# A change to a kernel

A Trainium2 kernel in raw Bass. Each change is traced through the code before it is run; then its result is given, and at the end why.

## The inputs

The reference program's inputs, by name, type and shape:

~~~text
L0_attn_hidden: float32 [4, 512, 256]
L0_attn_time_decay: float32 [256]
L0_attn_time_first: float32 [256]
L0_attn_time_mix_key: float32 [1, 1, 256]
L0_attn_time_mix_value: float32 [1, 1, 256]
L0_attn_time_mix_receptance: float32 [1, 1, 256]
L0_attn_Wk: float32 [256, 256]
L0_attn_Wv: float32 [256, 256]
L0_attn_Wr: float32 [256, 256]
L0_attn_Wo: float32 [256, 256]
L0_ffn_w_router: float32 [16, 256]
L0_ffn_w_gate: float32 [16, 256, 256]
L0_ffn_w_up: float32 [16, 256, 256]
L0_ffn_w_down: float32 [16, 256, 256]
~~~

## The kernel

This version passes the check below. Parts that the changes do not touch are left out, as marked.

~~~python
import concourse.bass as bass
from concourse import mybir
from contextlib import ExitStack
BATCH, SEQ, D = 4, 512, 256
E, TOPK = 16, 4
P = 128
C = D // P
TOK = BATCH * SEQ
T = TOK // P
TB = SEQ // P
ROWS = TOK * TOPK
UNIT = 2 * P
NEED = ROWS // UNIT
FIRST = NEED + 1
BLOCKS = -(-(E - 2) // 2)
NP = FIRST + 2 * BLOCKS
NT = 2 * NP
HALF = NEED // (BATCH * C)
LN_EPS = 1e-5
NEG_INF = -1e38
assert NEED % 2 == 0 and HALF == 4 and C == 2
def rwkv_times_moe(nc, x_in, vec_in, wkT_in, wvT_in, wrT_in, woT_in, wrouT_in, wgu_in, wd_in, out):
    f32, i32 = mybir.dt.float32, mybir.dt.int32
    f16 = mybir.dt.float16
    ALU = mybir.AluOpType
    ACT = mybir.ActivationFunctionType
    X = mybir.AxisListType.X
    xn_rows = nc.dram_tensor("xn_rows", [TOK, D], f32, kind="Internal").ap()
    y_rows = nc.dram_tensor("y_rows", [ROWS, D], f32, kind="Internal").ap()
    x_v = x_in.rearrange("b (t p) d -> p b t d", p=P)
    out_order = lambda a: a.rearrange("b (t p) d -> p (b t) d", p=P)
    out_v = out_order(out)
    xn_v = xn_rows.rearrange("(b t p) d -> p b t d", p=P, t=TB)
    y_v = y_rows.rearrange("(s t p) d -> p t s d", p=P, t=T)
    ctx = ExitStack()
    with ctx:
        def sb(name, shape, dt=f32):
            return ctx.enter_context(nc.sbuf_tensor(name, shape, dt))
        def sem(name):
            return ctx.enter_context(nc.semaphore(name))
        wdn = sb("wdn", [P, C, E, D])
        rows = sb("rows", [P, TOPK * T * D])
        y4 = rows[:, :].rearrange("p (s t n) -> p t s n", t=T, s=TOPK)
# ... lines 44 to 54 left out
        used = sb("used", [1, 6], i32)
        slot_done = sb("slot_done", [1, 2 * (TOPK - 1)], i32)
        coef4 = sb("coef4", [P, T, TOPK])
        XG = 4
        LAG = 6
        e_idx = sb("e_idx", [P, 2 * LAG], i32)
        XNT = C * BATCH * (SEQ + 1)
        MIXN = C * SEQ
        arena = sb("arena", [P, XNT + 6 * MIXN + 3 * C * D])
        at = [0]
        def carve(n):
            at[0] += n
            return arena[:, at[0] - n:at[0]]
# ... lines 68 to 75 left out
        hT = carve(2 * C * UNIT).rearrange("p (b h t) -> p b h t", b=2, h=C)
        ysb = carve(2 * 2 * D).rearrange("p (b j n) -> p b j n", b=2, j=2)
# ... lines 78 to 85 left out
        acc = arena[:, wkv_at:wkv_at + T * D].rearrange("p (t n) -> p t n", t=T)
# ... lines 87 to 90 left out
        LATE = 7 * D - P // 2
# ... lines 92 to 94 left out
        def scratch(*shape):
            n = 1
            for s in shape:
                n *= s
            v = scr_of[0][:, scr_at[0]:scr_at[0] + n]
            scr_at[0] += n
            assert scr_at[0] <= scr_end[0]
            if len(shape) == 1:
                return v
            names = "abc"[:len(shape)]
            return v.rearrange(f"p ({' '.join(names)}) -> p {' '.join(names)}", **dict(zip(names, shape)))
# ... lines 106 to 116 left out
        before, ones = (scratch(P // 2).bitcast(f16) for _ in range(2))
# ... lines 118 to 133 left out
        tend = scratch(E)
        dve_slots = lambda t: 2 + t % 2
        RING = 4
        ohA = sb("ohA", [P, RING, TOPK, NT], f16)
        ohB = sb("ohB", [P, RING, TOPK, P], f16)
        late_prod, eqs = (mix[0][w].rearrange("p c (u n) -> p (c u) n", n=TOPK * E) for w in range(2))
        wsel, coef = (mix[0][2][:, 0, n * T * E:(n + 1) * T * E].rearrange("p (t n) -> p t n", t=T) for n in range(2))
        flat_ohA = ohA[:, :, :, :].rearrange("p r s n -> p (r s n)").bitcast(f32)
        signed, token, odd, high = (flat_ohA[:, n * NT:(n + 1) * NT] for n in range(4))
        xre = [kT[:, n % C, (n // C) * SEQ:(n // C + 1) * SEQ].rearrange("p (t n) -> p t n", n=D) for n in range(T // 2)]
        ps = ctx.enter_context(nc.psum_tensor("ps", [P, 8, 512], f32))
        B_XT, B_G, B_HT, B_Y, B_R = 0, 1, 5, 6, 7
        XT_BANK, Y_BANK = [B_XT, B_HT], [B_Y, B_R]
        XN_BANK = [(B_XT, B_Y), (B_HT, B_G + 3)]
        S_BANK = [B_G, B_G + 1, B_G + 2, B_G + 3, B_XT, B_HT, B_R, B_Y]
        FRONT, BACK = range(5), range(5, T // 2)
        logits = ps[:, B_R, 0:T * E].rearrange("p (t e) -> p t e", t=T)
        LG_BANK = [B_G, B_G + 1, B_G, B_G + 2]
        prefix = ps[:, B_Y, 0:(T + 1) * E].rearrange("p (t e) -> p t e", t=T + 1)
        totals = prefix[:, T, :]
        table = [ps[:, B_HT, 0:NT], ps[:, B_XT, 0:NT]]
        x_in_s = [sem(f"x_in{b}") for b in range(BATCH)]
        route_in, proj_in, wo_in = sem("route_in"), sem("proj_in"), sem("wo_in")
        wgu_loaded, wdn_in = [sem(f"wgu_loaded{i}") for i in range(2)], sem("wdn_in")
        xn_stored = sem("xn_stored")
        consts = sem("consts")
        N_CONSTS = 13
        var_ready, rstd_ready, nbias_ready = sem("var_ready"), sem("rstd_ready"), sem("nbias_ready")
        lg_psum, lg_ready, lg_copied = sem("lg_psum"), sem("lg_ready"), sem("lg_copied")
        unmix_ready, shift_ready = sem("unmix_ready"), sem("shift_ready")
        scaled_ready, half_ready, back_ready = sem("scaled_ready"), sem("half_ready"), sem("back_ready")
        xn_ready = [sem(f"xn_ready{b}") for b in range(BATCH)]
        xnt_psum, xnt_ready = sem("xnt_psum"), sem("xnt_ready")
        zcol = sem("zcol")
        mix_ready = sem("mix_ready")
        decay_ready = sem("decay_ready")
        proj_psum, proj_out = sem("proj_psum"), sem("proj_out")
        logits_ready, z_ready, ez_ready = sem("logits_ready"), sem("z_ready"), sem("ez_ready")
        sel_ready, count_ready = sem("sel_ready"), sem("count_ready")
        digits_ready = sem("digits_ready")
        ohA_ready, ohB_ready, oh_used = sem("ohA_ready"), sem("ohB_ready"), sem("oh_used")
        slots_known, weights_ready = sem("slots_known"), sem("weights_ready")
        ended_ready, ended_psum, experts_ready = sem("ended_ready"), sem("ended_psum"), sem("experts_ready")
        index_ready, dst_ready = sem("index_ready"), sem("dst_ready")
        pool_turn, ei_ready = sem("pool_turn"), sem("ei_ready")
        xg_in = [sem(f"xg_in{i}") for i in range(XG)]
        y_out = [sem(f"y_out{i}") for i in range(2)]
        xt_psum, xt_ready = sem("xt_psum"), sem("xt_ready")
        gate_psum, up_psum, sg_ready, h_ready = sem("gate_psum"), sem("up_psum"), sem("sg_ready"), sem("h_ready")
        y_psum, y_ready = sem("y_psum"), sem("y_ready")
        args_ready, exps_ready = sem("args_ready"), sem("exps_ready")
        wkv_ready = sem("wkv_ready")
        dve_step, pool_step = sem("dve_step"), sem("pool_step")
        y_in = [sem(f"y_in{i}") for i in range(TOPK - 1)]
        y_last_in = [sem(f"y_last_in{i}") for i in range(T // 2)]
        xre_in = sem("xre_in")
        acc_ready, silu_ready, s_psum, ffn_times_s, res_ready = (
            sem("acc_ready"), sem("silu_ready"), sem("s_psum"), sem("ffn_times_s"), sem("res_ready"))
        out_stored = sem("out_stored")
        def wait(eng, s, value):
            if not isinstance(value, int) or value > 0:
                eng.wait_ge(s, value)
        def units_used(eng):
            return (eng.value_load(used[0:1, 0:1], min_val=NEED // 2, max_val=NP // 2),
                    eng.value_load(used[0:1, 1:2], min_val=FIRST - LAG, max_val=NP - LAG))
        def optional(eng, blocks, body):
            def level(k):
                if k < BLOCKS:
                    with eng.If(blocks > NEED // 2 + k):
                        body(FIRST + 2 * k)
                        body(FIRST + 2 * k + 1)
                        level(k + 1)
            level(0)
        block = ctx.enter_context(nc.Block())
        @block.sync
        def _(sp):
            for b in range(BATCH):
                sp.dma_start(x_sb[:, b * TB:(b + 1) * TB, :], x_v[:, b]).then_inc(x_in_s[b], 16)
            sp.dma_start(woT[:, :, :], woT_in.rearrange("(c p) n -> p c n", p=P)).then_inc(wo_in, 16)
            for b in range(BATCH):
                sp.wait_ge(xn_ready[b], TB)
                sp.dma_start(xn_v[:, b], x_sb[:, b * TB:(b + 1) * TB, :]).then_inc(xn_stored, 16)
            sp.dma_start(wdn[:, :, :, :].rearrange("p c e n -> p (c e n)"), wd_in).then_inc(wdn_in, 16)
            sp.wait_ge(slots_known, 3)
            def reload(b):
                sp.wait_ge(wkv_ready, C * (b + 1))
                for n in range(C * b, C * (b + 1)):
                    sp.dma_start(xre[n], out_order(x_in)[:, 2 * n:2 * n + 2, :]).then_inc(xre_in, 16)
            for b in range(BATCH - 1):
                reload(b)
            counts = [sp.value_load(slot_done[0:1, n:n + 1], min_val=1, max_val=32 * (NP // 2 + 1))
                      for n in range(2 * (TOPK - 1))]
            units = sp.value_load(used[0:1, 1:2], min_val=FIRST - LAG, max_val=NP - LAG) + LAG
            scattered = [sp.value_load(used[0:1, 3 + par:4 + par], min_val=32 * (NEED // 2), max_val=32 * (NP // 2 + 1))
                         for par in range(2)]
            for s in range(TOPK - 1):
                if s == TOPK - 2:
                    reload(BATCH - 1)
                for par in range(2):
                    sp.wait_ge(y_out[par], counts[2 * s + par])
                sp.dma_start(y4[:, :, s, :], y_v[:, :, s, :]).then_inc(y_in[s], 16)
            sp.wait_ge(y_psum, units)
            for par in range(2):
                sp.wait_ge(y_out[par], scattered[par])
            for n in range(T // 2):
                sp.dma_start(y4[:, 2 * n:2 * n + 2, TOPK - 1, :], y_v[:, 2 * n:2 * n + 2, TOPK - 1, :]).then_inc(y_last_in[n], 16)
            for n in range(T // 2):
                sp.wait_ge(res_ready, n + 1)
                sp.dma_start(out_v[:, 2 * n:2 * n + 2, :], acc[:, 2 * n:2 * n + 2, :]).then_inc(out_stored, 16)
            sp.wait_ge(out_stored, 16 * (T // 2))
        @block.gpsimd
        def _(pool):
            done = [0]
            def link(ins):
                done[0] += 1
                ins.then_inc(pool_step, 1)
                pool.wait_ge(pool_step, done[0])
            link(pool.memset(ident[:, :], 0.0))
            pool.affine_select(out=ident[:, :], in_=ident[:, :], compare_op=ALU.not_equal, fill=1.0,
# ... lines 253 to 281 left out
            pool.wait_ge(index_ready, 1)
            pool.wait_ge(xn_stored, 16 * BATCH)
            pool.wait_ge(mix_ready, 2 * 3)
            def wait_alone(s, value):
                wait(pool, s, value)
                if not isinstance(value, int):
                    pool.sem_inc(pool_turn, 1)
            def gather(i):
                wait(pool, xt_psum, i - XG + 1)
                for j in range(2):
                    pool.indirect_dma_start(out=xg[i % XG][:, j, :], out_offset=None, in_=xn_rows,
                                            in_offset=bass.IndirectOffsetOnAxis(ap=tok_idx[:, 2 * i + j:2 * i + j + 1], axis=0)
                                            ).then_inc(xg_in[i % XG], 16)
            def scatter(i, par, idx, n):
                wait_alone(y_ready, i + 1)
                for j in range(2):
                    pool.indirect_dma_start(out=y_rows, in_=ysb[:, par, j, :], in_offset=None,
                                            out_offset=bass.IndirectOffsetOnAxis(ap=idx[:, n + j:n + j + 1], axis=0),
                                            bounds_check=last_row, oob_is_err=False).then_inc(y_out[par], 16)
            last_row = pool.to_reg(ROWS - 1)
            def step(i):
                gather(i)
                if i == LAG:
                    pool.wait_ge(dst_ready, 1)
                if i >= LAG:
                    scatter(i - LAG, (i - LAG) % 2, dst_idx, 2 * (i - LAG))
            for i in range(FIRST):
                if i == 2:
                    pool.wait_ge(mix_ready, BATCH * 3)
                step(i)
            pool.wait_ge(slots_known, 3)
            blocks, low = units_used(pool)
            optional(pool, blocks, step)
            first = pool.value_load(used[0:1, 2:3], min_val=2 * (FIRST - LAG), max_val=2 * (NP - LAG))
            pool.tensor_copy(e_idx[:, :], dst_idx[:, bass.ds(first, 2 * LAG)]).then_inc(ei_ready, 1)
            pool.wait_ge(ei_ready, 1)
            for n in range(LAG):
                scatter(low + n, (FIRST - LAG + n) % 2, e_idx, 2 * n)
            def add(n, a, b, ready):
                pool.tensor_tensor(acc[:, 2 * n:2 * n + 2, :], a, b, ALU.add).then_inc(ready, 1)
            for n in BACK:
                tt = slice(2 * n, 2 * n + 2)
                pool.wait_ge(scaled_ready, n - BACK[0] + 1)
                add(n, y4[:, tt, 0, :], y4[:, tt, 1, :], half_ready)
            for n in BACK:
                tt = slice(2 * n, 2 * n + 2)
                pool.wait_ge(half_ready, n - BACK[0] + 1)
                pool.wait_ge(scaled_ready, len(BACK) + n - BACK[0] + 1)
                add(n, acc[:, tt, :], y4[:, tt, 2, :], back_ready)
            pool.wait_ge(xre_in, 16 * (T // 2))
            for n in range(T // 2):
                pool.wait_ge(ffn_times_s, n + 1)
                add(n, acc[:, 2 * n:2 * n + 2, :], xre[n], res_ready)
        @block.scalar
        def _(act):
            for dst, src in ((vec[:, :], vec_in), (wrou[:, :, :], wrouT_in.rearrange("(c p) n -> p c n", p=P))):
                act.dma_start(dst, src).then_inc(route_in, 16)
            for w, src in enumerate((wkT_in, wvT_in, wrT_in)):
                act.dma_start(wT[w], src.rearrange("(c p) n -> p c n", p=P)).then_inc(proj_in, 16)
            def load_expert(i):
                wait(act, up_psum, i - 1)
                expert = act.value_load(unit_expert[0:1, i:i + 1], min_val=0, max_val=E - 1)
                act.dma_start(wgu[:, i % 2].rearrange("p c n -> p (c n)"),
                              wgu_in[bass.ds(expert, 1)].rearrange("a p n -> p (a n)")).then_inc(wgu_loaded[i % 2], 16)
            def normalise(b):
                act.wait_ge(nbias_ready, b + 1)
                for t in range(b * TB, (b + 1) * TB):
                    nc.scalar.activation(x_sb[:, t, :], x_sb[:, t, :], ACT.Identity,
                                         bias=nbias[:, t:t + 1], scale=rstd[:, t:t + 1]).then_inc(xn_ready[b], 1)
            def evac_xnt(b):
                for c in range(C):
                    act.wait_ge(xnt_psum, C * b + c + 1)
                    nc.scalar.copy(xnT[:, c, b, 1:SEQ + 1], ps[:, XN_BANK[b % 2][c], :]).then_inc(xnt_ready, 1)
            def shifted(b, w):
                act.wait_ge(xnt_ready, C * (b + 1))
                if b == 0:
                    act.wait_ge(zcol, 1)
                    act.wait_ge(unmix_ready, 1)
                if b >= 2:
                    act.wait_ge(proj_psum, ((b - 2) * 3 + w + 1) * C)
                for c in range(C):
                    ins = nc.scalar.activation(mix[b % 2][w][:, c, :], xnT[:, c, b, 0:SEQ], ACT.Copy,
                                               scale=unmix[:, w * C + c:w * C + c + 1])
                ins.then_inc(shift_ready, 1)
# ... lines 366 to 379 left out
            for b in range(BATCH):
                for w in range(3):
                    for c in range(C):
# ... lines 383 to 386 left out
                        if w == 2 and n < 3 * C:
                            act.wait_ge(xn_stored, 16 * BATCH)
                        if w == 2:
                            nc.scalar.activation(dst, src, ACT.Sigmoid).then_inc(proj_out, 1)
                        else:
                            nc.scalar.copy(dst, src).then_inc(proj_out, 1)
                    if b == 0 and w == 0:
                        act.wait_ge(z_ready, 1)
# ... lines 395 to 397 left out
                    if b == 2 and w == 2:
                        act.wait_ge(experts_ready, 1)
                        load_expert(0)
                        load_expert(1)
            def next_expert(i, blocks=None):
                if i < FIRST:
                    load_expert(i)
                else:
                    with act.If(blocks > NEED // 2 + (i - FIRST) // 2):
                        load_expert(i)
            def evac_x(i):
                act.wait_ge(xt_psum, i + 1)
                wait(act, up_psum, i - 1)
                nc.scalar.copy(xTg[:, i % 2].rearrange("p c t -> p (c t)"), ps[:, XT_BANK[i % 2], :]).then_inc(xt_ready, 1)
            def silu(i, par):
                act.wait_ge(gate_psum, i + 1)
                wait(act, h_ready, i - 1)
                nc.scalar.activation(sg[:, par], ps[:, B_G + 2 * par, :], ACT.Silu).then_inc(sg_ready, 1)
            def evac_y(i, par, scattered):
                act.wait_ge(y_psum, i + 1)
                wait(act, y_out[par], scattered)
                nc.scalar.copy(ysb[:, par].rearrange("p j n -> p (j n)"), ps[:, Y_BANK[par], :]).then_inc(y_ready, 1)
            def step(i, blocks=None):
                evac_x(i)
                if i > 0:
                    if i <= NEED and (i - 1) % HALF == 1:
                        piece = (i - 1) // HALF
                        act.wait_ge(args_ready, piece + 1)
                        nc.scalar.activation(args, args, ACT.Exp).then_inc(exps_ready, 1)
                    silu(i - 1, (i - 1) % 2)
                    if i + 1 < NP:
                        next_expert(i + 1, blocks)
                if i > 1:
                    evac_y(i - 2, i % 2, 32 * ((i - 2) // 2))
            for i in range(FIRST - 1):
                step(i)
            act.wait_ge(slots_known, 3)
            blocks, low = units_used(act)
            step(FIRST - 1, blocks)
            optional(act, blocks, lambda i: step(i, blocks))
            silu(low + LAG - 1, (FIRST - 1) % 2)
            evac_y(low + LAG - 2, FIRST % 2,
                   act.value_load(used[0:1, 5:6], min_val=32 * (NEED // 2 - 1), max_val=32 * (NP // 2)))
            evac_y(low + LAG - 1, (FIRST - 1) % 2,
                   act.value_load(used[0:1, 4:5], min_val=32 * (NEED // 2), max_val=32 * (NP // 2)))
            act.wait_ge(y_in[0], 16)
            act.wait_ge(y_in[1], 16)
            for slots in ((0, 1), (2,)):
                if slots == (2,):
                    act.wait_ge(y_in[2], 16)
                for n in BACK:
                    for t in (2 * n, 2 * n + 1):
                        for k in slots:
                            ins = nc.scalar.activation(y4[:, t, k, :], y4[:, t, k, :], ACT.Copy, scale=coef4[:, t, k:k + 1])
                    ins.then_inc(scaled_ready, 1)
            for n in range(T // 2):
                act.wait_ge(acc_ready, n + 1)
                tt = slice(2 * n, 2 * n + 2)
                nc.scalar.activation(acc[:, tt, :], acc[:, tt, :], ACT.Silu).then_inc(silu_ready, 1)
        @block.tensor
        def _(pe):
            def product(dst, lhsT, rhs):
                for c in range(C):
                    ins = nc.tensor.matmul(dst, lhsT(c), rhs(c), start=(c == 0), stop=(c == C - 1))
                return ins
            def transpose_xn(b):
                for c in range(C):
                    wait(pe, xnt_ready, C * (b - 2) + c + 1)
                    for t in range(TB):
                        if c == 0:
                            pe.wait_ge(xn_ready[b], t + 1)
                        ins = nc.tensor.transpose(ps[:, XN_BANK[b % 2][c], t * P:(t + 1) * P],
                                                  x_sb[:, b * TB + t, c * P:(c + 1) * P], ident[:, :])
                    ins.then_inc(xnt_psum, 1)
            def route(b):
                pe.wait_ge(xnt_ready, C * (b + 1))
                if b == 2:
                    pe.wait_ge(lg_ready, 1)
                product(ps[0:E, LG_BANK[b], :], lambda c: wrou[:, c, :], lambda c: xnT[:, c, b, 1:SEQ + 1]).then_inc(lg_psum, 1)
            def logits_back(b):
                pe.wait_ge(lg_ready, b + 1)
                if b > 0:
                    pe.wait_ge(lg_copied, b)
                for t in range(TB):
                    ins = nc.tensor.transpose(logits[:, b * TB + t, :], lgT[:, b, t * P:(t + 1) * P], ident[0:E, 0:E])
                ins.then_inc(logits_ready, 1)
# ... lines 484 to 496 left out
            pe.wait_ge(proj_in, 16 * 3)
            def project(b, between=lambda n: None):
                for w in range(3):
                    pe.wait_ge(mix_ready, b * 3 + w + 1)
                    for c in range(C):
                        n = (b * 3 + w) * C + c
                        wait(pe, proj_out, n - 3)
                        product(ps[:, B_G + n % 4, :], lambda h: wT[w][:, h, c * P:(c + 1) * P],
                                lambda h: mix[b % 2][w][:, h, :]).then_inc(proj_psum, 1)
                        between(w * C + c)
            def count_rows(b):
                pe.wait_ge(sel_ready, b + 1)
                for t in range(b * TB, (b + 1) * TB):
                    later = T - t
                    nc.tensor.matmul(prefix[:, t + 1:, :], ones, sel[:, t, :].unsqueeze(1).to_broadcast([P, later, E]),
                                     start=(t == 0), stop=False)
                    ins = nc.tensor.matmul(prefix[:, t, :], before, sel[:, t, :], start=False, stop=(t == T - 1))
                if b == BATCH - 1:
                    ins.then_inc(count_ready, 1)
            def between0(n):
                if n == 0:
                    logits_back(BATCH - 1)
                    count_rows(0)
                    count_rows(1)
                if n == 1:
                    count_rows(2)
                if n == 2:
                    count_rows(3)
            def count_ended():
                pe.wait_ge(ended_ready, 1)
                nc.tensor.matmul(ps[0:1, B_R, 0:NP], ones[0:E, 0:1], ended, start=True, stop=True).then_inc(ended_psum, 1)
            placed = [0]
            def place_rows(tiles):
                for t in range(placed[0], placed[0] + tiles):
                    pe.wait_ge(ohA_ready, t + 1)
                    pe.wait_ge(ohB_ready, t + 1)
                    for s in range(TOPK):
                        ins = nc.tensor.matmul(table[1 - s // 2], ohB[:, t % RING, s], ohA[:, t % RING, s],
                                               start=(t == 0 and s % 2 == 0), stop=(t == T - 1 and s % 2 == 1))
                    ins.then_inc(oh_used, 1)
                placed[0] += tiles
# ... lines 538 to 543 left out
            def transpose_x(i):
                pe.wait_ge(xg_in[i % XG], 32 * (i // XG + 1))
                wait(pe, xt_ready, i - 1)
                for c in range(C):
                    for j in range(2):
                        ins = nc.tensor.transpose(ps[:, XT_BANK[i % 2], (c * 2 + j) * P:(c * 2 + j + 1) * P],
                                                  xg[i % XG][:, j, c * P:(c + 1) * P], ident[:, :])
                ins.then_inc(xt_psum, 1)
            def gate_up(i, par, loads):
                pe.wait_ge(xt_ready, i + 1)
                pe.wait_ge(wgu_loaded[par], loads)
                for half, free, done in ((0, sg_ready, gate_psum), (1, h_ready, up_psum)):
                    wait(pe, free, i - 1)
                    for h in range(C):
                        at_n = half * D + h * P
                        ins = product(ps[:, B_G + 2 * par + half, h * UNIT:(h + 1) * UNIT],
                                      lambda c: wgu[:, par, c, at_n:at_n + P],
                                      lambda c: xTg[:, par, c, :])
                    ins.then_inc(done, 1)
            def down(i, par, expert):
                pe.wait_ge(h_ready, i + 1)
                wait(pe, y_ready, i - 1)
                for j in range(2):
                    ins = product(ps[:, Y_BANK[par], j * D:(j + 1) * D], lambda h: hT[:, par, h, j * P:(j + 1) * P],
                                  lambda h: wdn[:, h, bass.ds(expert, 1), :].rearrange("p a n -> p (a n)"))
                ins.then_inc(y_psum, 1)
            def expert_of(i):
                return pe.value_load(unit_expert[0:1, bass.ds(i, 1)], min_val=0, max_val=E - 1)
            def step(i):
                transpose_x(i)
                if i > 0:
                    gate_up(i - 1, (i - 1) % 2, 16 * ((i - 1) // 2 + 1))
                if i == 2:
                    pe.wait_ge(wdn_in, 16)
                if i > 1:
                    down(i - 2, i % 2, expert_of(i - 2))
            pe.wait_ge(experts_ready, 1)
            for i in range(FIRST):
                if i == 1:
                    pe.wait_ge(proj_out, BATCH * 3 * C)
                step(i)
            blocks, low = units_used(pe)
            optional(pe, blocks, step)
            gate_up(low + LAG - 1, (FIRST - 1) % 2, 16 * blocks + 16)
            down(low + LAG - 2, FIRST % 2, expert_of(low + LAG - 2))
            down(low + LAG - 1, (FIRST - 1) % 2, expert_of(low + LAG - 1))
            pe.wait_ge(wo_in, 16)
            pe.wait_ge(wkv_ready, C * BATCH)
            for n in range(T // 2):
                if S_BANK[n] == Y_BANK[FIRST % 2]:
                    pe.wait_ge(y_ready, low + LAG - 1)
                elif S_BANK[n] == Y_BANK[(FIRST - 1) % 2]:
                    pe.wait_ge(y_ready, low + LAG)
                for j in range(2):
                    t = 2 * n + j
                    ins = product(ps[:, S_BANK[n], j * D:(j + 1) * D], lambda c: rT[:, c, t * P:(t + 1) * P],
                                  lambda c: woT[:, c, :])
                ins.then_inc(s_psum, 1)
        @block.vector
        def _(dve):
            V = nc.vector
            done = [0]
            def link(ins):
                done[0] += 1
                ins.then_inc(dve_step, 1)
                dve.wait_ge(dve_step, done[0])
            def inner(a, n=E):
                return a.unsqueeze(2).to_broadcast([a.shape[0], a.shape[1], n])
# ... lines 612 to 629 left out
            for b in (2, 3):
                dve.wait_ge(var_ready, b + 1)
                dve.wait_ge(rstd_ready, b + 1)
                for t in range(b * TB, (b + 1) * TB):
                    ins = V.tensor_scalar(x_sb[:, t, :], x_sb[:, t, :], mv[:, t, 0:1], rstd[:, t:t + 1],
                                          ALU.subtract, ALU.mult)
                ins.then_inc(xn_ready[b], TB)
            def mixed(b, w):
                dve.wait_ge(shift_ready, b * 3 + w + 1)
                for c in range(C):
                    ins = V.scalar_tensor_tensor(out=mix[b % 2][w][:, c, :], in0=xnT[:, c, b, 1:SEQ + 1],
                                                 scalar=vec[:, (2 + w) * C + c:(2 + w) * C + c + 1],
                                                 in1=mix[b % 2][w][:, c, :], op0=ALU.mult, op1=ALU.add)
                ins.then_inc(mix_ready, 1)
            flat = lambda a: a.rearrange("p a b -> p (a b)")
            def evac_logits(b):
                dve.wait_ge(lg_psum, b + 1)
                V.tensor_copy(lgT[:, b, :], ps[0:E, LG_BANK[b], :]).then_inc(lg_ready, 1)
            def choose(b):
                tt = slice(b * TB, (b + 1) * TB)
                dve.wait_ge(logits_ready, b + 1)
                V.tensor_copy(lg[:, tt], logits[:, tt]).then_inc(lg_copied, 1)
                dve.wait_ge(lg_copied, b + 1)
                for t in range(b * TB, (b + 1) * TB):
# ... lines 654 to 661 left out
                link(V.scalar_tensor_tensor(out=eq[:, tt], in0=pre[:, tt], scalar=float(TOPK), in1=eq[:, tt],
                                            op0=ALU.is_le, op1=ALU.mult))
                V.tensor_tensor(sel[:, tt], gt[:, tt], eq[:, tt], ALU.add).then_inc(sel_ready, 1)
            dve.wait_ge(consts, N_CONSTS)
            dve.wait_ge(decay_ready, 1)
# ... lines 667 to 677 left out
            choose(3)
            dve.wait_ge(sel_ready, BATCH)
            V.tensor_tensor(z, lg, inner(m8[:, :, 0]), ALU.subtract).then_inc(z_ready, 1)
            dve.wait_ge(count_ready, 1)
# ... lines 682 to 697 left out
            def row_weights():
                dve.wait_ge(ez_ready, 1)
                dve.wait_ge(proj_psum, (BATCH - 1) * 3 * C)
                V.tensor_reduce(rsum, prob, X, ALU.add)
                link(V.tensor_tensor_scan(flat(slot), flat(keep), flat(sel), 0.0, ALU.mult, ALU.add))
# ... lines 703 to 711 left out
                link(V.tensor_tensor(late4, eq4, by_slot(coef), ALU.mult))
                V.tensor_reduce(coef4[:, :, :], late4, X, ALU.add).then_inc(weights_ready, 1)
            def ended_before():
                link(V.tensor_tensor(tdiag, tend[0:E, :], ident[0:E, 0:E], ALU.mult))
                link(V.tensor_reduce(tcol, tdiag, X, ALU.add))
                V.tensor_scalar(ended, iota_row[0:E, 0:NP], float(UNIT), tcol, ALU.mult, ALU.is_ge).then_inc(ended_ready, 1)
            def slots_done():
                link(V.tensor_scalar(endi, tend[0:1, E - TOPK:E], 1.0 / P, None, ALU.mult))
# ... lines 720 to 723 left out
                link(V.tensor_scalar(used[:, 1:2], used[:, 0:1], 2, 1 - LAG, ALU.mult, ALU.add))
                V.tensor_scalar(used[:, 2:3], used[:, 1:2], 2, None, ALU.mult).then_inc(slots_known, 1)
                for par, more in ((0, 2), (1, 0)):
                    link(V.tensor_scalar(endp[:, par, :], endi[:, 0:TOPK - 1], more, None, ALU.add))
# ... lines 728 to 730 left out
            def expert_of_units():
                dve.wait_ge(ended_psum, 1)
                V.tensor_scalar(unit_expert[:, :], ps[0:1, B_R, 0:NP], float(E - 1), None, ALU.min).then_inc(experts_ready, 1)
            dve.wait_ge(digits_ready, 1)
            MIX_AT = {0: (1, 0), 2: (1, 1), 4: (1, 2), 6: (2, 0), 8: (2, 1), 9: (2, 2), 11: (3, 0), 13: (3, 1)}
# ... lines 736 to 759 left out
            link(V.tensor_scalar(dst_idx[:, :], token[:, :], -1.0, None, ALU.add))
            V.tensor_scalar(tok_idx[:, :], dst_idx[:, :], TOK - 1, None, ALU.bitwise_and).then_inc(index_ready, 1)
            mixed(3, 2)
            V.tensor_scalar(padt, signed[:, :], 0.0, padv, ALU.is_equal, ALU.mult)
# ... lines 764 to 768 left out
            row_weights()
            def hidden(i, par):
                dve.wait_ge(sg_ready, i + 1)
                dve.wait_ge(up_psum, i + 1)
                wait(dve, y_psum, i - 1)
                V.tensor_tensor(hT[:, par].rearrange("p h t -> p (h t)"), sg[:, par], ps[:, B_G + 2 * par + 1, :],
                                ALU.mult).then_inc(h_ready, 1)
            def wkv(o, c, part):
                piece = o * C + c
                cols = slice(o * SEQ, (o + 1) * SEQ)
                k, v, r = kT[:, c, cols], vT[:, c, cols], rT[:, c, cols]
                w, first = decay[:, c:c + 1], vec[:, C + c:C + c + 1]
                m_old, m_new = mrun[:, 0:SEQ], mrun[:, 1:SEQ + 1]
                e_keep, e_new, o_keep, o_new = (args[:, a, :] for a in range(4))
                H = SEQ // 2
                if part == 0:
                    V.memset(mrun[:, 0:1], NEG_INF)
                    V.memset(num[:, 0:1], 0.0)
                    V.memset(den[:, 0:1], 0.0)
                    link(V.tensor_tensor_scan(m_new, w.to_broadcast([P, SEQ]), k, NEG_INF, ALU.add, ALU.max))
                elif part == 1:
                    V.scalar_tensor_tensor(out=e_keep, in0=m_old, scalar=w, in1=m_new, op0=ALU.add, op1=ALU.subtract)
                    V.tensor_tensor(e_new, k, m_new, ALU.subtract)
                    link(V.scalar_tensor_tensor(out=ta, in0=k, scalar=first, in1=m_old, op0=ALU.add, op1=ALU.max))
                elif part == 2:
                    V.tensor_tensor(o_keep, m_old, ta, ALU.subtract)
                    V.scalar_tensor_tensor(out=o_new, in0=k, scalar=first, in1=ta, op0=ALU.add,
                                           op1=ALU.subtract).then_inc(args_ready, 1)
                elif part == 3:
                    dve.wait_ge(exps_ready, piece + 1)
                    link(V.tensor_tensor(tb, e_new, v, ALU.mult))
                    link(V.tensor_tensor_scan(num[:, 1:SEQ + 1], e_keep, tb, 0.0, ALU.mult, ALU.add))
                elif part == 4:
                    V.tensor_tensor_scan(den[:, 1:SEQ + 1], e_keep, e_new, 0.0, ALU.mult, ALU.add)
                    V.tensor_tensor(ta, o_new, v, ALU.mult)
                    link(V.tensor_tensor(tb, o_keep, num[:, 0:SEQ], ALU.mult))
                elif part == 5:
                    V.tensor_tensor(ta, ta, tb, ALU.add)
                    link(V.tensor_tensor(o_keep, o_keep, den[:, 0:SEQ], ALU.mult))
                elif part == 6:
                    link(V.tensor_tensor(o_keep, o_keep, o_new, ALU.add))
                elif part == 7:
                    V.reciprocal(o_keep[:, 0:H], o_keep[:, 0:H])
                elif part == 8:
                    link(V.reciprocal(o_keep[:, H:SEQ], o_keep[:, H:SEQ]))
                elif part == 9:
                    link(V.tensor_tensor(ta, ta, o_keep, ALU.mult))
                    V.tensor_tensor(r, ta, r, ALU.mult).then_inc(wkv_ready, 1)
                    dve.wait_ge(wkv_ready, piece + 1)
            PARTS = (((0,), (1, 2)), ((), (3,)), ((4,), (5, 6)), ((7,), (8, 9)))
            def step(i):
                piece, u = divmod(i, HALF)
                for part in PARTS[u][0] if i < NEED else ():
                    wkv(piece // C, piece % C, part)
                hidden(i, i % 2)
                for part in PARTS[u][1] if i < NEED else ():
                    wkv(piece // C, piece % C, part)
            for i in range(FIRST - 1):
                step(i)
            blocks, low = units_used(dve)
            optional(dve, blocks, lambda i: step(i - 1))
            hidden(low + LAG - 1, (FIRST - 1) % 2)
            def weighted(n, k):
                for t in (2 * n, 2 * n + 1):
                    if k == 0:
                        ins = V.tensor_scalar(acc[:, t, :], y4[:, t, 0, :], coef4[:, t, 0:1], None, ALU.mult)
                    else:
                        ins = V.scalar_tensor_tensor(out=acc[:, t, :], in0=y4[:, t, k, :], scalar=coef4[:, t, k:k + 1],
                                                     in1=acc[:, t, :], op0=ALU.mult, op1=ALU.add)
                return ins
            for k in range(TOPK - 1):
                dve.wait_ge(y_in[k], 16)
                for n in FRONT:
                    ins = weighted(n, k)
                link(ins)
            def gated(n):
                tt = slice(2 * n, 2 * n + 2)
                dve.wait_ge(silu_ready, n + 1)
                dve.wait_ge(s_psum, n + 1)
                V.tensor_tensor(acc[:, tt, :], acc[:, tt, :], ps[:, S_BANK[n], :].rearrange("p (t n) -> p t n", t=2),
                                ALU.mult).then_inc(ffn_times_s, 1)
            for n in range(T // 2):
                dve.wait_ge(y_last_in[n], 16)
                if n in BACK:
                    dve.wait_ge(back_ready, n - BACK[0] + 1)
                weighted(n, TOPK - 1).then_inc(acc_ready, 1)
                if n > 0:
                    gated(n - 1)
            gated(T // 2 - 1)
def kernel(**inputs):
    import numpy as np
    import concourse.bacc as bacc
    from concourse.bass_utils import run_bass_kernel_spmd
    a = {k.replace("L0_", ""): np.asarray(v) for k, v in inputs.items()}
    vecs = np.stack([a["attn_time_decay"], a["attn_time_first"], a["attn_time_mix_key"].reshape(-1),
                     a["attn_time_mix_value"].reshape(-1), a["attn_time_mix_receptance"].reshape(-1)])
    arrays = {
        "x_in": a["attn_hidden"],
        "vec_in": vecs.reshape(5, C, P).transpose(2, 0, 1).reshape(P, 5 * C),
        "wkT_in": a["attn_Wk"].T, "wvT_in": a["attn_Wv"].T, "wrT_in": a["attn_Wr"].T, "woT_in": a["attn_Wo"].T,
        "wrouT_in": a["ffn_w_router"].T,
        "wgu_in": np.stack([a["ffn_w_gate"].reshape(E, C, P, D), a["ffn_w_up"].reshape(E, C, P, D)], axis=3)
                    .transpose(0, 2, 1, 3, 4).reshape(E, P, C * 2 * D),
        "wd_in": a["ffn_w_down"].reshape(E, C, P, D).transpose(2, 1, 0, 3).reshape(P, C * E * D),
    }
    arrays = {k: np.ascontiguousarray(v) for k, v in arrays.items()}
    nc = bacc.Bacc("TRN2", target_bir_lowering=False, num_devices=1)
    args = [nc.dram_tensor(k, v.shape, mybir.dt.from_np(v.dtype), kind="ExternalInput").ap() for k, v in arrays.items()]
    out = nc.dram_tensor("out", arrays["x_in"].shape, mybir.dt.float32, kind="ExternalOutput").ap()
    rwkv_times_moe(nc, *args, out)
    r = run_bass_kernel_spmd(nc, [arrays], core_ids=[0])
    return r.results[0]["out"]
~~~

## The check

Each version is built for the chip and then run in the instruction-level simulator with its race detector on. The run must end, and the outputs must be finite and agree with the reference within bounds. A version can fail by a data race, a semaphore race, a deadlock, NaN or inf, wrong values, a read of memory that it has not written, or a refusal by the build. The simulator fills memory that was never written with NaN and refuses most reads of bytes that still belong to an earlier tile.

## Change 1, to the kernel above

~~~diff
--- before.py
+++ after.py
@@ -144,9 +144,10 @@
         ps = ctx.enter_context(nc.psum_tensor("ps", [P, 8, 512], f32))
         B_XT, B_G, B_HT, B_Y, B_R = 0, 1, 5, 6, 7
         XT_BANK, Y_BANK = [B_XT, B_HT], [B_Y, B_R]
+        LAST_Y_BANK = [(Y_BANK[FIRST % 2], B_XT), (Y_BANK[(FIRST - 1) % 2], B_HT)]
         XN_BANK = [(B_XT, B_Y), (B_HT, B_G + 3)]
         S_BANK = [B_G, B_G + 1, B_G + 2, B_G + 3, B_XT, B_HT, B_R, B_Y]
-        FRONT, BACK = range(5), range(5, T // 2)
+        ADDED, SUMMED, QUARTERS = range(4), range(4, T // 2), 4
         logits = ps[:, B_R, 0:T * E].rearrange("p (t e) -> p t e", t=T)
         LG_BANK = [B_G, B_G + 1, B_G, B_G + 2]
         prefix = ps[:, B_Y, 0:(T + 1) * E].rearrange("p (t e) -> p t e", t=T + 1)
@@ -161,7 +162,6 @@
         var_ready, rstd_ready, nbias_ready = sem("var_ready"), sem("rstd_ready"), sem("nbias_ready")
         lg_psum, lg_ready, lg_copied = sem("lg_psum"), sem("lg_ready"), sem("lg_copied")
         unmix_ready, shift_ready = sem("unmix_ready"), sem("shift_ready")
-        scaled_ready, half_ready, back_ready = sem("scaled_ready"), sem("half_ready"), sem("back_ready")
         xn_ready = [sem(f"xn_ready{b}") for b in range(BATCH)]
         xnt_psum, xnt_ready = sem("xnt_psum"), sem("xnt_ready")
         zcol = sem("zcol")
@@ -181,15 +181,17 @@
         xt_psum, xt_ready = sem("xt_psum"), sem("xt_ready")
         gate_psum, up_psum, sg_ready, h_ready = sem("gate_psum"), sem("up_psum"), sem("sg_ready"), sem("h_ready")
         y_psum, y_ready = sem("y_psum"), sem("y_ready")
+        last_y_psum, last_y_ready = sem("last_y_psum"), sem("last_y_ready")
         args_ready, exps_ready = sem("args_ready"), sem("exps_ready")
         wkv_ready = sem("wkv_ready")
         dve_step, pool_step = sem("dve_step"), sem("pool_step")
-        y_in = [sem(f"y_in{i}") for i in range(TOPK - 1)]
+        y_in = [sem(f"y_in{i}") for i in range(TOPK - 2)]
+        y_third_in = [sem(f"y_third_in{i}") for i in range(QUARTERS)]
         y_last_in = [sem(f"y_last_in{i}") for i in range(T // 2)]
         xre_in = sem("xre_in")
         acc_ready, silu_ready, s_psum, ffn_times_s, res_ready = (
             sem("acc_ready"), sem("silu_ready"), sem("s_psum"), sem("ffn_times_s"), sem("res_ready"))
-        out_stored = sem("out_stored")
+        out_stored, out_added, x_in_out = sem("out_stored"), sem("out_added"), sem("x_in_out")
         def wait(eng, s, value):
             if not isinstance(value, int) or value > 0:
                 eng.wait_ge(s, value)
@@ -219,11 +221,13 @@
                 sp.wait_ge(wkv_ready, C * (b + 1))
                 for n in range(C * b, C * (b + 1)):
                     sp.dma_start(xre[n], out_order(x_in)[:, 2 * n:2 * n + 2, :]).then_inc(xre_in, 16)
-            for b in range(BATCH - 1):
-                reload(b)
+            reload(0)
+            halves = lambda a: a.rearrange("b s d -> (b s) d")[0:len(ADDED) * 2 * P]
+            sp.dma_start(halves(out), halves(x_in)).then_inc(x_in_out, 16)
+            reload(1)
+            reload(2)
             counts = [sp.value_load(slot_done[0:1, n:n + 1], min_val=1, max_val=32 * (NP // 2 + 1))
                       for n in range(2 * (TOPK - 1))]
-            units = sp.value_load(used[0:1, 1:2], min_val=FIRST - LAG, max_val=NP - LAG) + LAG
             scattered = [sp.value_load(used[0:1, 3 + par:4 + par], min_val=32 * (NEED // 2), max_val=32 * (NP // 2 + 1))
                          for par in range(2)]
             for s in range(TOPK - 1):
@@ -231,16 +235,22 @@
                     reload(BATCH - 1)
                 for par in range(2):
                     sp.wait_ge(y_out[par], counts[2 * s + par])
-                sp.dma_start(y4[:, :, s, :], y_v[:, :, s, :]).then_inc(y_in[s], 16)
-            sp.wait_ge(y_psum, units)
+                if s < TOPK - 2:
+                    sp.dma_start(y4[:, :, s, :], y_v[:, :, s, :]).then_inc(y_in[s], 16)
+                else:
+                    for q in range(QUARTERS):
+                        tt = slice(q * TB, (q + 1) * TB)
+                        sp.dma_start(y4[:, tt, s, :], y_v[:, tt, s, :]).then_inc(y_third_in[q], 16)
+            sp.wait_ge(last_y_psum, 2 * 2)
             for par in range(2):
                 sp.wait_ge(y_out[par], scattered[par])
             for n in range(T // 2):
                 sp.dma_start(y4[:, 2 * n:2 * n + 2, TOPK - 1, :], y_v[:, 2 * n:2 * n + 2, TOPK - 1, :]).then_inc(y_last_in[n], 16)
-            for n in range(T // 2):
-                sp.wait_ge(res_ready, n + 1)
+            for n in SUMMED:
+                sp.wait_ge(res_ready, n - SUMMED[0] + 1)
                 sp.dma_start(out_v[:, 2 * n:2 * n + 2, :], acc[:, 2 * n:2 * n + 2, :]).then_inc(out_stored, 16)
-            sp.wait_ge(out_stored, 16 * (T // 2))
+            sp.wait_ge(out_stored, 16 * len(SUMMED))
+            sp.wait_ge(out_added, 16 * len(ADDED))
         @block.gpsimd
         def _(pool):
             done = [0]
@@ -315,23 +325,19 @@
             first = pool.value_load(used[0:1, 2:3], min_val=2 * (FIRST - LAG), max_val=2 * (NP - LAG))
             pool.tensor_copy(e_idx[:, :], dst_idx[:, bass.ds(first, 2 * LAG)]).then_inc(ei_ready, 1)
             pool.wait_ge(ei_ready, 1)
-            for n in range(LAG):
+            for n in range(LAG - 2):
                 scatter(low + n, (FIRST - LAG + n) % 2, e_idx, 2 * n)
-            def add(n, a, b, ready):
-                pool.tensor_tensor(acc[:, 2 * n:2 * n + 2, :], a, b, ALU.add).then_inc(ready, 1)
-            for n in BACK:
-                tt = slice(2 * n, 2 * n + 2)
-                pool.wait_ge(scaled_ready, n - BACK[0] + 1)
-                add(n, y4[:, tt, 0, :], y4[:, tt, 1, :], half_ready)
-            for n in BACK:
-                tt = slice(2 * n, 2 * n + 2)
-                pool.wait_ge(half_ready, n - BACK[0] + 1)
-                pool.wait_ge(scaled_ready, len(BACK) + n - BACK[0] + 1)
-                add(n, acc[:, tt, :], y4[:, tt, 2, :], back_ready)
-            pool.wait_ge(xre_in, 16 * (T // 2))
-            for n in range(T // 2):
+            for n in range(2):
+                for j in range(2):
+                    pool.wait_ge(last_y_ready, 2 * n + j + 1)
+                    column = 2 * (LAG - 2 + n) + j
+                    pool.indirect_dma_start(out=y_rows, in_=ysb[:, (FIRST + n) % 2, j, :], in_offset=None,
+                                            out_offset=bass.IndirectOffsetOnAxis(ap=e_idx[:, column:column + 1], axis=0),
+                                            bounds_check=last_row, oob_is_err=False).then_inc(y_out[(FIRST + n) % 2], 16)
+            pool.wait_ge(x_in_out, 16)
+            for n in ADDED:
                 pool.wait_ge(ffn_times_s, n + 1)
-                add(n, acc[:, 2 * n:2 * n + 2, :], xre[n], res_ready)
+                pool.dma_start(out_v[:, 2 * n:2 * n + 2, :], acc[:, 2 * n:2 * n + 2, :], accum_op=ALU.add).then_inc(out_added, 16)
         @block.scalar
         def _(act):
             for dst, src in ((vec[:, :], vec_in), (wrou[:, :, :], wrouT_in.rearrange("(c p) n -> p c n", p=P))):
@@ -436,20 +442,11 @@
             step(FIRST - 1, blocks)
             optional(act, blocks, lambda i: step(i, blocks))
             silu(low + LAG - 1, (FIRST - 1) % 2)
-            evac_y(low + LAG - 2, FIRST % 2,
-                   act.value_load(used[0:1, 5:6], min_val=32 * (NEED // 2 - 1), max_val=32 * (NP // 2)))
-            evac_y(low + LAG - 1, (FIRST - 1) % 2,
-                   act.value_load(used[0:1, 4:5], min_val=32 * (NEED // 2), max_val=32 * (NP // 2)))
-            act.wait_ge(y_in[0], 16)
-            act.wait_ge(y_in[1], 16)
-            for slots in ((0, 1), (2,)):
-                if slots == (2,):
-                    act.wait_ge(y_in[2], 16)
-                for n in BACK:
-                    for t in (2 * n, 2 * n + 1):
-                        for k in slots:
-                            ins = nc.scalar.activation(y4[:, t, k, :], y4[:, t, k, :], ACT.Copy, scale=coef4[:, t, k:k + 1])
-                    ins.then_inc(scaled_ready, 1)
+            for n, (par, column) in enumerate(((FIRST % 2, 5), ((FIRST - 1) % 2, 4))):
+                act.wait_ge(y_out[par], act.value_load(used[0:1, column:column + 1], min_val=32 * (NEED // 2 - 1), max_val=32 * (NP // 2)))
+                for j in range(2):
+                    act.wait_ge(last_y_psum, 2 * n + j + 1)
+                    nc.scalar.copy(ysb[:, par, j, :], ps[:, LAST_Y_BANK[n][j], j * D:(j + 1) * D]).then_inc(last_y_ready, 1)
             for n in range(T // 2):
                 act.wait_ge(acc_ready, n + 1)
                 tt = slice(2 * n, 2 * n + 2)
@@ -560,13 +557,19 @@
                                       lambda c: wgu[:, par, c, at_n:at_n + P],
                                       lambda c: xTg[:, par, c, :])
                     ins.then_inc(done, 1)
+            def down_tile(bank, j, par, expert):
+                return product(ps[:, bank, j * D:(j + 1) * D], lambda h: hT[:, par, h, j * P:(j + 1) * P],
+                               lambda h: wdn[:, h, bass.ds(expert, 1), :].rearrange("p a n -> p (a n)"))
             def down(i, par, expert):
                 pe.wait_ge(h_ready, i + 1)
                 wait(pe, y_ready, i - 1)
+                down_tile(Y_BANK[par], 0, par, expert)
+                down_tile(Y_BANK[par], 1, par, expert).then_inc(y_psum, 1)
+            def down_last(n, i, par, expert):
+                pe.wait_ge(h_ready, i + 1)
+                wait(pe, y_ready, i - 1)
                 for j in range(2):
-                    ins = product(ps[:, Y_BANK[par], j * D:(j + 1) * D], lambda h: hT[:, par, h, j * P:(j + 1) * P],
-                                  lambda h: wdn[:, h, bass.ds(expert, 1), :].rearrange("p a n -> p (a n)"))
-                ins.then_inc(y_psum, 1)
+                    down_tile(LAST_Y_BANK[n][j], j, par, expert).then_inc(last_y_psum, 1)
             def expert_of(i):
                 return pe.value_load(unit_expert[0:1, bass.ds(i, 1)], min_val=0, max_val=E - 1)
             def step(i):
@@ -585,15 +588,14 @@
             blocks, low = units_used(pe)
             optional(pe, blocks, step)
             gate_up(low + LAG - 1, (FIRST - 1) % 2, 16 * blocks + 16)
-            down(low + LAG - 2, FIRST % 2, expert_of(low + LAG - 2))
-            down(low + LAG - 1, (FIRST - 1) % 2, expert_of(low + LAG - 1))
+            down_last(0, low + LAG - 2, FIRST % 2, expert_of(low + LAG - 2))
+            down_last(1, low + LAG - 1, (FIRST - 1) % 2, expert_of(low + LAG - 1))
             pe.wait_ge(wo_in, 16)
             pe.wait_ge(wkv_ready, C * BATCH)
             for n in range(T // 2):
-                if S_BANK[n] == Y_BANK[FIRST % 2]:
-                    pe.wait_ge(y_ready, low + LAG - 1)
-                elif S_BANK[n] == Y_BANK[(FIRST - 1) % 2]:
-                    pe.wait_ge(y_ready, low + LAG)
+                for m in range(2):
+                    if S_BANK[n] in LAST_Y_BANK[m]:
+                        pe.wait_ge(last_y_ready, 2 * m + LAST_Y_BANK[m].index(S_BANK[n]) + 1)
                 for j in range(2):
                     t = 2 * n + j
                     ins = product(ps[:, S_BANK[n], j * D:(j + 1) * D], lambda c: rT[:, c, t * P:(t + 1) * P],
@@ -823,11 +825,6 @@
                 hidden(i, i % 2)
                 for part in PARTS[u][1] if i < NEED else ():
                     wkv(piece // C, piece % C, part)
-            for i in range(FIRST - 1):
-                step(i)
-            blocks, low = units_used(dve)
-            optional(dve, blocks, lambda i: step(i - 1))
-            hidden(low + LAG - 1, (FIRST - 1) % 2)
             def weighted(n, k):
                 for t in (2 * n, 2 * n + 1):
                     if k == 0:
@@ -836,25 +833,48 @@
                         ins = V.scalar_tensor_tensor(out=acc[:, t, :], in0=y4[:, t, k, :], scalar=coef4[:, t, k:k + 1],
                                                      in1=acc[:, t, :], op0=ALU.mult, op1=ALU.add)
                 return ins
-            for k in range(TOPK - 1):
-                dve.wait_ge(y_in[k], 16)
-                for n in FRONT:
+            def summed(k, groups):
+                for n in groups:
                     ins = weighted(n, k)
                 link(ins)
+            for i in range(FIRST - 2):
+                step(i)
+            for part in PARTS[HALF - 1][0] + PARTS[HALF - 1][1]:
+                wkv(BATCH - 1, C - 1, part)
+            blocks, low = units_used(dve)
+            optional(dve, blocks, lambda i: hidden(i - 2, i % 2))
+            groups = range(T // 2)
+            dve.wait_ge(y_in[0], 16)
+            summed(0, groups)
+            hidden(low + LAG - 2, FIRST % 2)
+            dve.wait_ge(y_in[1], 16)
+            summed(1, groups[:6])
+            hidden(low + LAG - 1, (FIRST - 1) % 2)
+            summed(1, groups[6:])
+            for q in range(QUARTERS):
+                dve.wait_ge(y_third_in[q], 16)
+                summed(2, groups[2 * q:2 * q + 2])
             def gated(n):
                 tt = slice(2 * n, 2 * n + 2)
                 dve.wait_ge(silu_ready, n + 1)
                 dve.wait_ge(s_psum, n + 1)
                 V.tensor_tensor(acc[:, tt, :], acc[:, tt, :], ps[:, S_BANK[n], :].rearrange("p (t n) -> p t n", t=2),
                                 ALU.mult).then_inc(ffn_times_s, 1)
-            for n in range(T // 2):
+            def residual(n):
+                tt = slice(2 * n, 2 * n + 2)
+                dve.wait_ge(ffn_times_s, n + 1)
+                V.tensor_tensor(acc[:, tt, :], acc[:, tt, :], xre[n], ALU.add).then_inc(res_ready, 1)
+            dve.wait_ge(xre_in, 16 * (T // 2))
+            for n in groups:
                 dve.wait_ge(y_last_in[n], 16)
-                if n in BACK:
-                    dve.wait_ge(back_ready, n - BACK[0] + 1)
                 weighted(n, TOPK - 1).then_inc(acc_ready, 1)
                 if n > 0:
                     gated(n - 1)
+                if n - 2 in SUMMED:
+                    residual(n - 2)
+            residual(T // 2 - 2)
             gated(T // 2 - 1)
+            residual(T // 2 - 1)
 def kernel(**inputs):
     import numpy as np
     import concourse.bacc as bacc
~~~

### Trace

1. The diff, hunk by hunk.
- Constants: `LAST_Y_BANK` is added; `FRONT, BACK` become `ADDED` = 0..3, `SUMMED` = 4..7, `QUARTERS` = 4.
- Semaphores: `scaled_ready`, `half_ready`, `back_ready` go. `last_y_psum`, `last_y_ready`, `y_third_in[4]`, `out_added`, `x_in_out` come; `y_in` shrinks to two.
- sync: a DRAM copy `halves(x_in)` to `halves(out)`; slot 2 loaded in quarters; `y_psum` wait becomes `last_y_psum >= 4`; only groups 4..7 stored from here.
- gpsimd: the last two units scattered per half; `add` replaced by an accumulating DMA into `out_v` for groups 0..3.
- scalar: last two evacuations per half; scaling of `y4` removed.
- tensor: `down_last` into banks of `LAST_Y_BANK`; waits before the S products changed.
- vector: tail reordered, `hidden` of the last two units mixed with `summed`; `residual` added.

2. Constants. T=16, NEED=32, FIRST=33, NP=47, LAG=6. Let U = low+LAG, the number of units; `used[:, 1:2]` is 2*used0+1-LAG, so U is odd, 33..47. `Y_BANK` = [6,7], hence `LAST_Y_BANK` = [(7,0),(6,5)]. Unit U-2 is odd (par 1), unit U-1 even (par 0), which matches `FIRST % 2` and `(FIRST - 1) % 2`.

3. Are banks 7, 0, 6, 5 free when `down_last` writes them? For U-2, `wait(pe, y_ready, i - 1)` needs U-3, so unit U-4 has left bank 7. Bank 0 last held transpose U-1; `gate_up(U-1)` ran earlier on PE with `xt_ready >= U`. For U-1, `y_ready >= U-2`: scalar's ordinary steps run to U-1 and evacuate to U-3, exactly U-2 increments, so the wait can be met and bank 6 is free. Bank 5 held transpose U-2, covered by the same `xt_ready >= U`. The two halves of a unit lie in different banks, so scalar reads 7 while PE writes 0. The Trainium skill makes a collision a matter of bank and quadrant; these are disjoint.

4. S products. Banks 1..4 (n=0..3): `down_last(1)` waits `h_ready >= U`, so every read of gate and up banks is over. n=4, bank 0: m=0, index 1, `last_y_ready >= 2`. n=5, bank 5: `>= 4`. n=6, bank 7: `>= 1`. n=7, bank 6: `>= 3`. Scalar increments in the order 7,0,6,5, so each value names the right read.

5. Scalar's `ysb` rewrite. For par 1 it waits column 5, for par 0 column 4, the same columns as before; scatters U-4 and U-3 must have ended. Pool issues those in `range(LAG - 2)`, units U-6..U-3, before any wait on `last_y_ready`. The value bounds hold: at U=33 column 5 is 32*15=480, the stated minimum. Columns of `e_idx` for the last units are 8,9 and 10,11 of 12, with par 1 then 0. Consistent.

6. Does the reordered vector stream compute every `hidden` and every `wkv` part? `range(FIRST - 2)` gives steps 0..30; the printed loop then does piece 7, parts 7,8,9, formerly in step 31. `optional(... hidden(i - 2, i % 2))` runs 31..U-3 for i=33..U-1, and the tail does U-2 and U-1. At U=33 the optional part is empty and the tail does 31 and 32. None is lost or doubled.

7. Could `dve.wait_ge(y_in[0], 16)` before `hidden(U-2)` hang? Slot 0's load needs `counts[0..1]`. `slots_done` is partly left out, but the printed `tend[0:1, E - TOPK:E]` ties slot s to the end of expert 12+s. If that end is at most U-2, units up to U-3 suffice. Down of U-3 needs `h_ready >= U-2`, met by hidden 0..U-3. PE's `gate_up(U-1)` needs `sg_ready` and `h_ready >= U-2`; scalar's `silu(U-1)` needs `h_ready >= U-2`. All are met without `hidden(U-2)`. Experts 13, 14, 15 follow expert 12, and with 8192 rows over 16 experts each averages two units, so the end lies well short of U-2. Only a routing that leaves nearly all of the last three experts empty would hang here; rows that skewed are not implied by anything shown. Slot 1 before `hidden(U-1)` is looser still: unit U-2 can finish through `down_last(0)`.

8. SP order: reload(3) waits `wkv_ready >= 8`, which the vector stream now reaches before any `y_in` wait. `reload` does not sit ahead of slots 0 and 1. The wait on `last_y_psum >= 4` marks the same PE point as the old `y_psum >= units`, since all downs are then complete.

9. `acc` is now written before `hidden` of U-2 and U-1, where it was written after. Does it overlay `hT`, `sg` or `ysb`? It starts at `wkv_at`, 4096 columns; the lines setting it are left out. The wkv scratch that the printed code uses (`mrun`, `num`, `den` of 513, `args` 2048, `ta`, `tb` 512) totals 4611, and it is used alongside `hT` and `ysb` in every step, so it is disjoint from them. A 4096-column `acc` from its start fits inside if that scratch was carved together. The wkv writes are finished: part 9 waits `wkv_ready` after its last instruction. No printed line shows an overlap.

10. Same-engine hazards. The Trainium skill warns that consecutive Vector instructions do not make a read-after-write safe without a semaphore. `summed` ends in `link(ins)`, and completion is in order on that queue; slot 1 is split at group 6 with a link each. Slot 2's quarter q covers tiles 4q..4q+3, equal to groups 2q, 2q+1. `weighted(n, 3)` follows the last link. `gated` waits `silu_ready`; `residual` waits `ffn_times_s >= n+1` on its own engine. Inside the loop residual(4), (5) fall at n=6,7; (6), (7) come after. `res_ready` therefore counts 4,5,6,7 as SP expects, and `xre_in >= 128` precedes them.

11. The accumulating DMA. Groups 0..3 are tiles 0..7, rows 0..1023 of `out`; `halves` copies `len(ADDED) * 2 * P` = 1024 rows. Exactly the same rows, finite before the add. Pool waits `x_in_out >= 16`, the complete count of a single DMA, then `ffn_times_s`. The Trainium skill allows accumulation only from GpSimd, which is where it is issued, and warns that an overlapping access loses writes: the four DMAs touch disjoint rows and the copy has landed. Both sides are f32, so no cast. SP's stores touch rows 1024 onward.

12. Semaphores. `out_stored` and `out_added` are each awaited only at their full 64. `y_third_in` has one DMA each. The two halves of a last scatter share `y_out[par]`, but SP waits for the total, and the next lower multiple is already reached by scalar's wait. About four semaphores more. The removed Pool and scalar waits on `y_in`, `scaled_ready` and `back_ready` protected only the removed work.

13. Weighing. No certain fault appears. The riskiest new accesses are the early `acc` writes, whose placement is partly unprinted, and the accumulating DMA into `out`, closed by `pool.wait_ge(x_in_out, 16)`. The early `y_in[0]` wait depends on routing but has several units of slack. The forecast is a pass; a hang or a race through unprinted overlays is the residual risk.

Verdict before the run: it passes the check (chance of passing: 82 in 100).

### Result

The version passed the check.

## Why change 1 passed

A near version failed with a data race:

~~~text
PsumBankConflict: PSUM bank conflict (core 0): Activation READ(ps) and the earlier PE WRITE(ps) both use PSUM bank 7, partitions 0-31, and nothing orders them: the earlier instruction is PE instruction #821 and engine Activation is only synchronized with PE instructions through #819.
Prior Instruction I-4687 :  PE Matmult out=[dt.float32@ps_set+3840:[[4096, 128], [1, 256]]] in=[dt.float32@wdn_set:R[PE_tmp_4683][[8192, 128], [1, 256]], dt.float32@arena_set+4992:[[11784, 128], [1, 128]]] start_tensor_calc=False stop_tensor_calc=True tile_size=(128, 128) tile_position=(0, 0)  update:S[last_y_psum]++1
[cut]
~~~

From that version to this one (the hunks that bear on the fault; 3 others are left out):

~~~diff
--- before.py
+++ after.py
@@ -145,4 +145,5 @@
         B_XT, B_G, B_HT, B_Y, B_R = 0, 1, 5, 6, 7
         XT_BANK, Y_BANK = [B_XT, B_HT], [B_Y, B_R]
+        LAST_Y_BANK = [(Y_BANK[FIRST % 2], B_XT), (Y_BANK[(FIRST - 1) % 2], B_HT)]
         XN_BANK = [(B_XT, B_Y), (B_HT, B_G + 3)]
         S_BANK = [B_G, B_G + 1, B_G + 2, B_G + 3, B_XT, B_HT, B_R, B_Y]
@@ -445,5 +447,5 @@
                 for j in range(2):
                     act.wait_ge(last_y_psum, 2 * n + j + 1)
-                    nc.scalar.copy(ysb[:, par, j, :], ps[:, Y_BANK[par], j * D:(j + 1) * D]).then_inc(last_y_ready, 1)
+                    nc.scalar.copy(ysb[:, par, j, :], ps[:, LAST_Y_BANK[n][j], j * D:(j + 1) * D]).then_inc(last_y_ready, 1)
             for n in range(T // 2):
                 act.wait_ge(acc_ready, n + 1)
@@ -556,17 +558,17 @@
                                       lambda c: xTg[:, par, c, :])
                     ins.then_inc(done, 1)
-            def down_tile(j, par, expert):
-                return product(ps[:, Y_BANK[par], j * D:(j + 1) * D], lambda h: hT[:, par, h, j * P:(j + 1) * P],
+            def down_tile(bank, j, par, expert):
+                return product(ps[:, bank, j * D:(j + 1) * D], lambda h: hT[:, par, h, j * P:(j + 1) * P],
                                lambda h: wdn[:, h, bass.ds(expert, 1), :].rearrange("p a n -> p (a n)"))
             def down(i, par, expert):
                 pe.wait_ge(h_ready, i + 1)
                 wait(pe, y_ready, i - 1)
-                down_tile(0, par, expert)
-                down_tile(1, par, expert).then_inc(y_psum, 1)
-            def down_last(i, par, expert):
+                down_tile(Y_BANK[par], 0, par, expert)
+                down_tile(Y_BANK[par], 1, par, expert).then_inc(y_psum, 1)
+            def down_last(n, i, par, expert):
                 pe.wait_ge(h_ready, i + 1)
                 wait(pe, y_ready, i - 1)
                 for j in range(2):
-                    down_tile(j, par, expert).then_inc(last_y_psum, 1)
+                    down_tile(LAST_Y_BANK[n][j], j, par, expert).then_inc(last_y_psum, 1)
             def expert_of(i):
                 return pe.value_load(unit_expert[0:1, bass.ds(i, 1)], min_val=0, max_val=E - 1)
@@ -587,13 +589,12 @@
             optional(pe, blocks, step)
             gate_up(low + LAG - 1, (FIRST - 1) % 2, 16 * blocks + 16)
-            down_last(low + LAG - 2, FIRST % 2, expert_of(low + LAG - 2))
-            down_last(low + LAG - 1, (FIRST - 1) % 2, expert_of(low + LAG - 1))
+            down_last(0, low + LAG - 2, FIRST % 2, expert_of(low + LAG - 2))
+            down_last(1, low + LAG - 1, (FIRST - 1) % 2, expert_of(low + LAG - 1))
             pe.wait_ge(wo_in, 16)
             pe.wait_ge(wkv_ready, C * BATCH)
             for n in range(T // 2):
-                if S_BANK[n] == Y_BANK[FIRST % 2]:
-                    pe.wait_ge(last_y_ready, 2)
-                elif S_BANK[n] == Y_BANK[(FIRST - 1) % 2]:
-                    pe.wait_ge(last_y_ready, 4)
+                for m in range(2):
+                    if S_BANK[n] in LAST_Y_BANK[m]:
+                        pe.wait_ge(last_y_ready, 2 * m + LAST_Y_BANK[m].index(S_BANK[n]) + 1)
                 for j in range(2):
                     t = 2 * n + j
~~~

The place most easily broken is the per-half handoff of the last two units. PE raises `last_y_psum` after each 256-column half, and scalar copies that half at once while PE writes the next.

The near version kept both halves in `Y_BANK[par]`. Its message names a PE write at `ps_set+3840`. That is 7*512+256, the second half of bank 7. Scalar's read of bank 7 was synchronized through PE #819, not #821. The wait `last_y_psum, 2 * n + j + 1` orders scalar after the half it copies and not after the next one. Most likely the pair is the n=0, j=0 copy against the j=1 product.

The deciding rule comes from the PSUM skill page and agrees with the message: two engines may not touch one bank and quadrant together, even at disjoint columns.

`LAST_Y_BANK` gives (7, 0) and (6, 5), so PE's successive halves go to 7, 0, 6, 5, and no later one returns to a bank being copied. The S products do return, and each waits for its own copy through `2 * m + LAST_Y_BANK[m].index(S_BANK[n]) + 1`: bank 7 at 1, bank 0 at 2, bank 6 at 3, bank 5 at 4. Before the change, one `y_psum` increment followed both halves. A chip was not run.

The trace in hindsight. The forecast was right. Step 3 decided it: "scalar reads 7 while PE writes 0" is exactly what the near version lacked, and step 4 closes the reuse of those banks.

Step 8 is false where it says "`reload` does not sit ahead of slots 0 and 1". `reload(0)`, `reload(1)` and `reload(2)` precede the slot loop, waiting for `wkv_ready` 2, 4 and 6; only `reload(3)` comes at `s == TOPK - 2`.

Step 12 misplaces a wait: `back_ready` was awaited by vector, while Pool's removed waits were on `scaled_ready`, `half_ready` and `xre_in`. Step 7's "looser still" for slot 1 does not follow: by its own averages, slot 0 needs two units after expert 12, where three experts hold about six, and slot 1 needs one after expert 13, where two hold about four.

Step 7's slack and the column values in step 5 rested on partly left-out lines, and step 9's layout on unprinted ones. For the simulated input, the pass settles the doubts about a hang at `y_in[0]` and an overlay of `acc`; other routings were not run.

To carry over. When a change lets another engine copy part of a PSUM result while PE still writes the rest, check that the parts lie in different banks (or quadrants), and that each later writer of those banks waits for that part's own copy.
